# A change to a kernel

A Trainium2 kernel in raw Bass. Each change is traced through the code before it is run; then its result is given, and at the end why.

## The inputs

The reference program's inputs, by name, type and shape:

~~~text
x: float32 [1, 16, 2048, 2048]
L0_conv_qw1: float32 [1, 2048, 1, 2, 16]
L0_conv_qw2: float32 [1, 2048, 1, 2, 16]
L0_conv_kw1: float32 [1, 2048, 1, 2, 16]
L0_conv_kw2: float32 [1, 2048, 1, 2, 16]
L0_conv_qdd: float32 [1, 2048, 1, 16]
L0_conv_kdd: float32 [1, 2048, 1, 16]
L0_conv_w: float32 [1, 16, 16]
L1_conv_qw1: float32 [1, 2048, 1, 2, 16]
L1_conv_qw2: float32 [1, 2048, 1, 2, 16]
L1_conv_kw1: float32 [1, 2048, 1, 2, 16]
L1_conv_kw2: float32 [1, 2048, 1, 2, 16]
L1_conv_qdd: float32 [1, 2048, 1, 16]
L1_conv_kdd: float32 [1, 2048, 1, 16]
L1_conv_w: float32 [1, 16, 16]
L2_conv_w: float32 [1, 16, 16]
L2_conv_qw1: float32 [1, 2048, 1, 2, 16]
L2_conv_qw2: float32 [1, 2048, 1, 2, 16]
L2_conv_kw1: float32 [1, 2048, 1, 2, 16]
L2_conv_kw2: float32 [1, 2048, 1, 2, 16]
L2_conv_qdd: float32 [1, 2048, 1, 16]
L2_conv_kdd: float32 [1, 2048, 1, 16]
L3_conv_qw1: float32 [1, 2048, 1, 2, 16]
L3_conv_qw2: float32 [1, 2048, 1, 2, 16]
L3_conv_kw1: float32 [1, 2048, 1, 2, 16]
L3_conv_kw2: float32 [1, 2048, 1, 2, 16]
L3_conv_qdd: float32 [1, 2048, 1, 16]
L3_conv_kdd: float32 [1, 2048, 1, 16]
L3_conv_w: float32 [1, 16, 16]
~~~

## The kernel

This version passes the check below.

~~~python
from contextlib import ExitStack
import concourse.bass as bass
from concourse import mybir
F32 = mybir.dt.float32
ALU = mybir.AluOpType
ACT = mybir.ActivationFunctionType
P = 128
C = 16
L = 4
RANK = 2
T = S = 2048
G8 = P // C
TC = 256
SC = P
TG = TC // G8
SG = SC // G8
CHUNKS = T // TC
PAIRS = S // SC // 2
FREE = C * TC
BANK = 512
UNITS = FREE // BANK
AG = BANK // P
BG = BANK // TC
MIX_BANKS = 4
BX_BANKS = 2
TR_BANKS = 2
STAGE = 4
DMA = 16
HALF = 16
A_UNITS = L * TG // HALF
RAW = HALF * C * RANK
COEF = HALF * (RANK + 1)
KS = 2 * RANK * C + C
POOL_C = 12
HK_OPS = RANK * (C - 1)
K2_OPS = RANK * C - POOL_C - 1
V_SLOTS = 4
B_STEPS, A_STEPS = 4, 5
class Step:
    def __init__(self, it, k, ch, pr, first=False, last=False, chunk_end=False):
        self.it, self.k, self.ch, self.pr = it, k, ch, pr
        self.first, self.last, self.chunk_end = first, last, chunk_end
        self.has_m, self.has_e = not (last and k == 4), not first
        self.m_slot, self.e_slot = k % 2, (k + 1) % 2
        self.m_layer = 0 if k in (0, 1, 4) else 2
        self.e_layer = 1 if k in (1, 2) else 3
        self.parity = k % 2
        self.tr_extra = UNITS * {0: 0, 1: 0, 2: 1, 3: 3, 4: 5}[k]
    def count(self, per_step, extra=0):
        return self.it * (4 * per_step) + (per_step * self.k + extra)
    def transposed(self, extra=0):
        return self.it * (6 * UNITS) + (self.tr_extra + extra)
    def pairs(self, per_pair, extra=0):
        return self.it * per_pair + extra
def build_program(nc, x_t, x_s, q_second, q_coef, k_second, k_coef, k_scalars, w, shapes, out):
    with ExitStack() as ctx:
        def sb(name, cols):
            return ctx.enter_context(nc.sbuf_tensor(name, [P, cols], F32))
        def sem(name):
            return ctx.enter_context(nc.semaphore(name))
        by_t = [sb(f"by_t{x}", FREE) for x in "ab"]
        by_s = [sb(f"by_s{x}", FREE) for x in "ab"]
        pixels = [sb(f"pixels{x}", FREE) for x in "ab"]
        stage = sb("stage", STAGE * BANK)
        a_table = [sb(f"a_table{l}", TG * P) for l in range(L)]
        b_table = [sb(f"b_table{j}", SG * P) for j in range(2)]
        b_second = [sb(f"b_second{j}", RAW) for j in range(2)]
        b_coef = [sb(f"b_coef{j}", COEF) for j in range(2)]
        a_second = [sb(f"a_second{j}", RAW) for j in range(2)]
        a_coef = [sb(f"a_coef{j}", COEF) for j in range(2)]
        rank_terms = sb("rank_terms", RAW)
        diag_terms = sb("diag_terms", HALF * C)
        compact = sb("compact", HALF * C)
        hk = sb("hk", 2 * RANK * TC)
        v = sb("v", V_SLOTS * TC)
        kscal = [sb(f"kscal{j}", KS) for j in range(2)]
        w_eye = sb("w_eye", L * C)
        consts = sb("consts", P + 2 * G8 + 2 * C)
        ident = consts[:, 0:P]
        same_t = consts[:, P:P + G8]
        same_s = consts[:, P + G8:P + 2 * G8]
        eye_t = consts[:, P + 2 * G8:P + 2 * G8 + C]
        eye_s = consts[:, P + 2 * G8 + C:]
        mix_psum = [ctx.enter_context(nc.psum_tensor(f"mix_psum{i}", [P, BANK], F32)) for i in range(MIX_BANKS)]
        bx_psum = [ctx.enter_context(nc.psum_tensor(f"bx_psum{i}", [P, BANK], F32)) for i in range(BX_BANKS)]
        tr_psum = [ctx.enter_context(nc.psum_tensor(f"tr_psum{i}", [P, BANK], F32)) for i in range(TR_BANKS)]
        consts_in = sem("consts_in")
        by_t_in = [sem(f"by_t_in_{x}") for x in "ab"]
        by_s_in = [sem(f"by_s_in_{x}") for x in "ab"]
        by_s_moved = [sem(f"by_s_moved_{x}") for x in "ab"]
        bx_moved = [sem(f"bx_moved{j}") for j in range(STAGE)]
        stored = [sem(f"stored_{x}") for x in "ab"]
        b_raw_in = [sem(f"b_raw_in{j}") for j in range(2)]
        a_raw_in = [sem(f"a_raw_in{j}") for j in range(2)]
        kscal_in = [sem(f"kscal_in{j}") for j in range(2)]
        transposed = sem("transposed")
        bx_ready = sem("bx_ready")
        mixed = sem("mixed")
        by_t_copied = sem("by_t_copied")
        bx_staged = sem("bx_staged")
        hk_begun = sem("hk_begun")
        scaled = sem("scaled")
        v_ready = sem("v_ready")
        hk_added = sem("hk_added")
        added = sem("added")
        k2_added = sem("k2_added")
        v_added = sem("v_added")
        e_complete = sem("e_complete")
        w_eye_ready = sem("w_eye_ready")
        a_table_step = sem("a_table_step")
        b_table_step = sem("b_table_step")
        b_built = sem("b_built")
        a_built = sem("a_built")
        block = ctx.enter_context(nc.Block())
        def channel(slot, c):
            return pixels[slot][:, c * TC:(c + 1) * TC]
        def pixel_unit(slot, u):
            return pixels[slot][:, :].rearrange("s (q g) -> s q g", g=TG)[:, :, u * AG:(u + 1) * AG]
        def hk_of(step, i):
            j = step.parity * RANK + i
            return hk[:, j * TC:(j + 1) * TC]
        def k1(step, i, c):
            j = i * C + c
            return kscal[step.parity][:, j:j + 1]
        def k2(step, i, c):
            j = (RANK + i) * C + c
            return kscal[step.parity][:, j:j + 1]
        def kdd(step, c):
            return kscal[step.parity][:, 2 * RANK * C + c:2 * RANK * C + c + 1]
        def for_all_steps(eng, body, prologue):
            prologue()
            def pair(ch, pr, chunk_end=False, last=False):
                it = eng.snap(ch * PAIRS + pr) if not (isinstance(ch, int) and isinstance(pr, int)) else ch * PAIRS + pr
                for k in (1, 2, 3, 4):
                    body(Step(it, k, ch, pr, last=last, chunk_end=chunk_end))
            with eng.Fori(0, CHUNKS - 1) as ch:
                with eng.Fori(0, PAIRS - 1) as pr:
                    pair(ch, pr)
                pair(ch, PAIRS - 1, chunk_end=True)
            with eng.Fori(0, PAIRS - 1) as pr:
                pair(CHUNKS - 1, pr)
            pair(CHUNKS - 1, PAIRS - 1, last=True)
        step0 = Step(0, 0, 0, 0, first=True)
        @block.sync
        def _(sp):
            def load_by_t(slot, it):
                nc.sync.dma_start(by_t[slot][:, :], x_t[bass.ds(it * 2 + slot, 1)].rearrange("a p f -> (a p) f")
                                  ).then_inc(by_t_in[slot], DMA)
            def load_by_s(slot, it):
                nc.sync.dma_start(by_s[slot][:, :], x_s[bass.ds(it * 2 + slot, 1)].rearrange("a p f -> (a p) f")
                                  ).then_inc(by_s_in[slot], DMA)
            def load_b_raw(parity, half_layer, slot, pr):
                j = (pr * 2 + slot) * 2 + half_layer
                src = k_second[bass.ds(j, 1)].rearrange("a s f -> (a s) f").unsqueeze(1).to_broadcast([G8, C, RAW])
                nc.sync.dma_start(b_second[parity][:, :], src).then_inc(b_raw_in[parity], DMA)
                nc.sync.dma_start(b_coef[parity][:, :], k_coef[bass.ds(j, 1)].rearrange("a p f -> (a p) f")
                                  ).then_inc(b_raw_in[parity], DMA)
            def load_kscal(parity, half_layer, slot, pr):
                j = (pr * 2 + slot) * 2 + half_layer
                nc.sync.dma_start(kscal[parity][:, :], k_scalars[bass.ds(j, 1)].rearrange("a p f -> (a p) f")
                                  ).then_inc(kscal_in[parity], DMA)
            def move_bx(st):
                m = st.m_slot
                for u in range(UNITS):
                    sp.wait_ge(bx_staged, st.count(UNITS, u + 1))
                    for h in range(BG):
                        g = u * BG + h
                        src = stage[:, (u % STAGE) * BANK + h * TC:(u % STAGE) * BANK + (h + 1) * TC]
                        dst = pixels[m][g * G8:(g + 1) * G8, :].rearrange("s (c t) -> s c t", c=C)
                        nc.sync.dma_start(dst, src).then_inc(bx_moved[u % STAGE], DMA)
            def move_by_s(st):
                e = st.e_slot
                for g in range(SG):
                    src = pixels[e][g * G8:(g + 1) * G8, :].rearrange("s (c t) -> s c t", c=C)
                    nc.sync.dma_start(by_s[e][:, g * TC:(g + 1) * TC], src).then_inc(by_s_moved[e], DMA)
            def body(st):
                k = st.k
                nxt = 0 if st.chunk_end or st.last else st.pr + 1
                raw = {1: (1, 1, st.pr), 2: (0, 0, nxt), 3: (0, 1, nxt), 4: (1, 0, nxt)}[k]
                if k == 1 or (k <= 3 and not st.last):
                    sp.wait_ge(b_built, st.count(1, 1))
                    load_b_raw(st.parity, *raw)
                if not (st.last and k == 4):
                    src = {1: (0, 1, st.pr), 2: (1, 0, st.pr), 3: (1, 1, st.pr), 4: (0, 0, nxt)}[k]
                    sp.wait_ge(hk_added, st.count(HK_OPS, 1 - HK_OPS))
                    load_kscal(1 - st.parity, *src)
                if k == 3 and not st.last:
                    sp.wait_ge(bx_ready, st.count(UNITS))
                    load_by_s(0, st.it + 1)
                if k == 4 and not st.last:
                    sp.wait_ge(bx_ready, st.count(UNITS))
                    load_by_s(1, st.it + 1)
                    sp.wait_ge(stored[0], st.pairs(DMA, DMA))
                    load_by_t(0, st.it + 1)
                if st.has_m:
                    move_bx(st)
                sp.wait_ge(e_complete, st.count(1))
                e = st.e_slot
                if st.e_layer == 1:
                    move_by_s(st)
                else:
                    nc.sync.dma_start(out[bass.ds(st.it * 2 + e, 1)].rearrange("a p f -> (a p) f"),
                                      pixels[e][:, :]).then_inc(stored[e], DMA)
                if k == 4 and not st.last:
                    load_by_t(1, st.it + 1)
                if k == 4:
                    sp.wait_ge(stored[1], st.pairs(DMA, DMA))
                    if st.last:
                        sp.wait_ge(stored[0], st.pairs(DMA, DMA))
                    else:
                        load_b_raw(st.parity, *raw)
            def prologue():
                nc.sync.dma_start(consts[:, :], shapes).then_inc(consts_in, DMA)
                nc.sync.dma_start(w_eye[:, :], w.unsqueeze(1).to_broadcast([C, G8, L * C])).then_inc(consts_in, DMA)
                load_b_raw(0, 0, 0, 0)
                load_b_raw(1, 0, 1, 0)
                load_kscal(1, 0, 0, 0)
                load_by_s(0, 0)
                load_by_t(0, 0)
                load_by_s(1, 0)
                load_by_t(1, 0)
                sp.wait_ge(b_built, 1)
                load_b_raw(0, 1, 0, 0)
                move_bx(step0)
            for_all_steps(sp, body, prologue)
        @block.tensor
        def _(pe):
            def transposes(st, slot, first_unit):
                for u in range(UNITS):
                    pe.wait_ge(by_t_copied, st.transposed(first_unit + u + 1))
                    for g in range(AG):
                        src = pixel_unit(slot, u)[:, :, g]
                        last = nc.tensor.matmul(tr_psum[u % TR_BANKS][:, g * P:(g + 1) * P], src, ident,
                                                is_transpose=True, start=True, stop=True)
                    last.then_inc(transposed, 1)
            def b_products(st):
                m = st.m_slot
                if st.m_layer == 0:
                    pe.wait_ge(by_s_in[m], (st.pairs(DMA, DMA * (2 if st.k == 4 else 1))))
                else:
                    pe.wait_ge(by_s_moved[m], st.pairs(SG * DMA, SG * DMA))
                pe.wait_ge(b_built, st.count(1, 1))
                for u in range(UNITS):
                    if not (st.first and u < BX_BANKS):
                        pe.wait_ge(bx_staged, st.count(UNITS, u + 1 - BX_BANKS))
                    for h in range(BG):
                        g = u * BG + h
                        last = nc.tensor.matmul(bx_psum[u % BX_BANKS][:, h * TC:(h + 1) * TC],
                                                b_table[st.parity][:, g * P:(g + 1) * P],
                                                by_s[m][:, g * TC:(g + 1) * TC], start=True, stop=True)
                    last.then_inc(bx_ready, 1)
            def a_products(st, slot, layer, unit0, tr_units):
                for u in range(UNITS):
                    if tr_units is not None:
                        pe.wait_ge(by_t_copied, st.transposed(tr_units + u + 1 + TR_BANKS))
                    if not (st.first and u < MIX_BANKS):
                        pe.wait_ge(added, st.count(2 * UNITS, unit0 + u + 1 - MIX_BANKS))
                    for g in range(AG):
                        j = u * AG + g
                        last = nc.tensor.matmul(mix_psum[u % MIX_BANKS][:, g * P:(g + 1) * P],
                                                by_t[slot][:, j * P:(j + 1) * P],
                                                a_table[layer][:, j * P:(j + 1) * P], start=True, stop=True)
                    last.then_inc(mixed, 1)
            def wait_a_table(st, layer, next_chunk=False):
                pe.wait_ge(a_built, st.ch * A_UNITS + (A_UNITS * next_chunk + 2 * (layer + 1)))
            def body(st):
                pe.wait_ge(added, st.count(2 * UNITS, -UNITS))
                transposes(st, st.e_slot, 0)
                if st.m_layer == 2:
                    pe.wait_ge(e_complete, st.count(1, -1))
                    transposes(st, st.m_slot, UNITS)
                if st.has_m:
                    b_products(st)
                wait_a_table(st, st.e_layer)
                a_products(st, st.e_slot, st.e_layer, -UNITS, 0)
                if st.has_m:
                    wait_a_table(st, st.m_layer, next_chunk=st.chunk_end and st.k == 4)
                    if st.m_layer == 0:
                        pe.wait_ge(by_t_in[st.m_slot], st.pairs(DMA, DMA * (2 if st.k == 4 else 1)))
                    a_products(st, st.m_slot, st.m_layer, 0, UNITS if st.m_layer == 2 else None)
            def prologue():
                pe.wait_ge(consts_in, 2 * DMA)
                b_products(step0)
                wait_a_table(step0, 0)
                pe.wait_ge(by_t_in[0], DMA)
                a_products(step0, 0, 0, 0, None)
            for_all_steps(pe, body, prologue)
        @block.scalar
        def _(act):
            def copy_transposes(st, slot, first_unit, after=None):
                for u in range(UNITS):
                    act.wait_ge(transposed, st.transposed(first_unit + u + 1))
                    nc.scalar.activation(by_t[slot][:, u * BANK:(u + 1) * BANK], tr_psum[u % TR_BANKS][:, :],
                                         ACT.Copy).then_inc(by_t_copied, 1)
                    if after:
                        after(u)
            def stage_bx(st, after=None):
                for u in range(UNITS):
                    act.wait_ge(bx_ready, st.count(UNITS, u + 1))
                    if not (st.first and u < STAGE):
                        act.wait_ge(bx_moved[u % STAGE], st.count(2 * BG * DMA, (u // STAGE) * BG * DMA))
                    nc.scalar.activation(stage[:, (u % STAGE) * BANK:(u % STAGE + 1) * BANK], bx_psum[u % BX_BANKS][:, :],
                                         ACT.Copy).then_inc(bx_staged, 1)
                    if after:
                        after(u)
            def scale_by_kdd(st, c):
                if c:
                    act.wait_ge(hk_added, st.count(HK_OPS, RANK * c - HK_OPS))
                ch = channel(st.e_slot, c)
                nc.scalar.activation(ch, ch, ACT.Copy, scale=kdd(st, c)).then_inc(scaled, 1)
            def body(st):
                act.wait_ge(kscal_in[st.parity], st.pairs(2 * DMA, DMA * {1: 1, 2: 1, 3: 2, 4: 2}[st.k]))
                act.wait_ge(added, st.count(2 * UNITS, -UNITS))
                for i in range(RANK):
                    nc.scalar.activation(hk_of(st, i), channel(st.e_slot, 0), ACT.Copy,
                                         scale=k1(st, i, 0)).then_inc(hk_begun, 1)
                copy_transposes(st, st.e_slot, 0)
                pending = list(range(C))
                def some(n):
                    def run(u):
                        for _ in range(n):
                            if pending:
                                scale_by_kdd(st, pending.pop(0))
                    return run
                if st.m_layer == 2:
                    copy_transposes(st, st.m_slot, UNITS, some(1))
                if st.has_m:
                    stage_bx(st, some(1 if st.m_layer == 2 else 2))
                some(C)(0)
                for c in range(POOL_C):
                    if c == 0:
                        act.wait_ge(hk_added, st.count(HK_OPS))
                    act.wait_ge(v_added, st.count(POOL_C, c + 1 - POOL_C))
                    j = c % V_SLOTS
                    nc.scalar.activation(v[:, j * TC:(j + 1) * TC], hk_of(st, 1), ACT.Copy,
                                         scale=k2(st, 1, c)).then_inc(v_ready, 1)
            def prologue():
                act.sem_inc(by_t_copied, TR_BANKS)
                stage_bx(step0)
            for_all_steps(act, body, prologue)
        @block.vector
        def _(dve):
            def add_mixed(st, slot, unit0, u):
                dve.wait_ge(mixed, st.count(2 * UNITS, unit0 + u + 1))
                dst = pixel_unit(slot, u)
                src = mix_psum[u % MIX_BANKS][:, :].rearrange("s (g q) -> s q g", g=AG)
                nc.vector.tensor_tensor(dst, src, dst, ALU.add).then_inc(added, 1)
            def bx_in_pixels(st):
                for j in range(STAGE):
                    dve.wait_ge(bx_moved[j], st.count(2 * BG * DMA, 2 * BG * DMA))
            def body(st):
                e = st.e_slot
                dve.wait_ge(kscal_in[st.parity], st.pairs(2 * DMA, DMA * {1: 1, 2: 1, 3: 2, 4: 2}[st.k]))
                dve.wait_ge(added, st.count(2 * UNITS, -UNITS))
                for c in range(1, C):
                    for i in range(RANK):
                        j = RANK * (c - 1) + i
                        if c == 1:
                            dve.wait_ge(hk_begun, st.count(RANK, i + 1 - RANK))
                        else:
                            dve.wait_ge(hk_added, st.count(HK_OPS, j - 1 - HK_OPS))
                        nc.vector.scalar_tensor_tensor(out=hk_of(st, i), in0=channel(e, c), scalar=k1(st, i, c),
                                                       in1=hk_of(st, i), op0=ALU.mult, op1=ALU.add
                                                       ).then_inc(hk_added, 1)
                dve.wait_ge(scaled, st.count(C))
                for u in range(UNITS):
                    add_mixed(st, e, -UNITS, u)
                terms = [(c, 0) for c in range(C)] + [(c, 1) for c in range(POOL_C, C)]
                units = list(range(UNITS)) if st.has_m else []
                dve.wait_ge(hk_added, st.count(HK_OPS))
                dve.wait_ge(added, st.count(2 * UNITS))
                for n, (c, i) in enumerate(terms[:-1]):
                    if i == 1:
                        dve.wait_ge(k2_added, st.count(K2_OPS, c + 1 - K2_OPS))
                    nc.vector.scalar_tensor_tensor(out=channel(e, c), in0=hk_of(st, i), scalar=k2(st, i, c),
                                                   in1=channel(e, c), op0=ALU.mult, op1=ALU.add
                                                   ).then_inc(k2_added, 1)
                    if n % 2 and n >= 3 and units:
                        if units[0] == 0:
                            bx_in_pixels(st)
                        add_mixed(st, st.m_slot, 0, units.pop(0))
                for u in units:
                    add_mixed(st, st.m_slot, 0, u)
                dve.wait_ge(k2_added, st.count(K2_OPS))
                dve.wait_ge(v_added, st.count(POOL_C, V_SLOTS))
                c, i = terms[-1]
                nc.vector.scalar_tensor_tensor(out=channel(e, c), in0=hk_of(st, i), scalar=k2(st, i, c),
                                               in1=channel(e, c), op0=ALU.mult, op1=ALU.add).then_inc(e_complete, 1)
            def prologue():
                bx_in_pixels(step0)
                for u in range(UNITS):
                    add_mixed(step0, 0, 0, u)
            for_all_steps(dve, body, prologue)
        @block.gpsimd
        def _(pool):
            def build_compact(second, coef, eye, w, step, before):
                grid = compact[:, :].rearrange("p (g c) -> p g c", c=C)
                diag = diag_terms[:, :].rearrange("p (g c) -> p g c", c=C)
                terms = rank_terms[:, :].rearrange("p (g i c) -> p g i c", i=RANK, c=C)
                nc.gpsimd.tensor_tensor(
                    rank_terms[:, :].rearrange("p (g c) -> p g c", c=C),
                    second[:, :].rearrange("p (g c) -> p g c", c=C),
                    coef[:, 0:HALF * RANK].unsqueeze(2).to_broadcast([P, HALF * RANK, C]), ALU.mult).then_inc(step, 1)
                pool.wait_ge(step, before + 1)
                nc.gpsimd.tensor_tensor(grid, terms[:, :, 0, :], terms[:, :, 1, :], ALU.add).then_inc(step, 1)
                nc.gpsimd.tensor_tensor(
                    diag, eye.unsqueeze(1).to_broadcast([P, HALF, C]),
                    coef[:, HALF * RANK:].unsqueeze(2).to_broadcast([P, HALF, C]), ALU.mult).then_inc(step, 1)
                pool.wait_ge(step, before + 3)
                nc.gpsimd.tensor_tensor(grid, grid, diag, ALU.add).then_inc(step, 1)
                pool.wait_ge(step, before + 4)
                if w is not None:
                    nc.gpsimd.tensor_tensor(grid, grid, w.unsqueeze(1).to_broadcast([P, HALF, C]),
                                            ALU.add).then_inc(step, 1)
                    pool.wait_ge(step, before + 5)
                return grid
            def build_b_table(parity, before):
                grid = build_compact(b_second[parity], b_coef[parity], eye_s, None, b_table_step, before)
                nc.gpsimd.tensor_tensor(
                    b_table[parity][:, :].rearrange("p (g s c) -> p g s c", s=G8, c=C),
                    grid.unsqueeze(2).to_broadcast([P, HALF, G8, C]),
                    same_s.unsqueeze(1).unsqueeze(3).to_broadcast([P, HALF, G8, C]), ALU.mult).then_inc(b_built, 1)
            def build_a_half(layer, half, before):
                build_compact(a_second[half], a_coef[half], eye_t, w_eye[:, layer * C:(layer + 1) * C],
                              a_table_step, before)
                nc.gpsimd.tensor_tensor(
                    a_table[layer][:, half * HALF * P:(half + 1) * HALF * P].rearrange("p (g t) -> p g t", t=G8),
                    compact[:, :].unsqueeze(2).to_broadcast([P, HALF * C, G8]),
                    same_t.unsqueeze(1).to_broadcast([P, HALF * C, G8]), ALU.mult).then_inc(a_built, 1)
            def build_b(st):
                par = 1 - st.parity
                loads = {0: 1, 1: 2, 2: 2, 3: 3, 4: 3}[st.k]
                pool.wait_ge(b_raw_in[par], st.pairs(2 * 2 * DMA, loads * 2 * DMA))
                pool.wait_ge(b_built, st.count(1, 1))
                halves = {1: 0, 2: 0, 3: 2, 4: 4}[st.k] if st.chunk_end else 0
                if st.first:
                    pool.wait_ge(a_built, 2)
                else:
                    pool.wait_ge(a_built, st.ch * A_UNITS + (A_UNITS + halves))
                    pool.wait_ge(bx_ready, st.count(UNITS))
                build_b_table(par, st.count(B_STEPS, B_STEPS))
            def load_a_raw(ch, layer, half):
                j = (ch * L + layer) * 2 + half
                src = q_second[bass.ds(j, 1)].to_broadcast([C, G8, RAW])
                nc.gpsimd.dma_start(a_second[half][:, :], src).then_inc(a_raw_in[half], DMA)
                nc.gpsimd.dma_start(a_coef[half][:, :], q_coef[bass.ds(j, 1)].rearrange("a p f -> (a p) f")
                                    ).then_inc(a_raw_in[half], DMA)
            def build_a(ch, layer, b_tables, free=None):
                for half in range(2):
                    if not (isinstance(ch, int) and ch == 0 and layer == 0):
                        pool.wait_ge(a_built, ch * A_UNITS + (2 * layer + half - 1))
                    load_a_raw(ch, layer, half)
                pool.wait_ge(b_built, b_tables)
                if free is not None:
                    pool.wait_ge(*free)
                for half in range(2):
                    pool.wait_ge(a_raw_in[half], ch * (L * 2 * DMA) + (layer + 1) * 2 * DMA)
                    if half or layer or not (isinstance(ch, int) and ch == 0):
                        pool.wait_ge(a_built, ch * A_UNITS + (2 * layer + half))
                    build_a_half(layer, half, ch * (A_UNITS * A_STEPS) + (2 * layer + half) * A_STEPS)
            def add_v(st):
                for c in range(POOL_C):
                    pool.wait_ge(v_ready, st.count(POOL_C, c + 1 - POOL_C))
                    pool.wait_ge(k2_added, st.count(K2_OPS, c + 1 - K2_OPS))
                    ch = channel(st.e_slot, c)
                    j = c % V_SLOTS
                    term = nc.gpsimd.tensor_tensor(ch, ch, v[:, j * TC:(j + 1) * TC], ALU.add)
                    term.then_inc(v_added, 1)
            def body(st):
                if not (st.last and st.k >= 3):
                    build_b(st)
                add_v(st)
                if st.chunk_end and st.k >= 2:
                    layer = st.k - 2
                    build_a(st.ch + 1, layer, st.count(1, 2), (mixed, st.count(2 * UNITS, -UNITS)))
                    if layer == 2:
                        build_a(st.ch + 1, 3, st.count(1, 2), (mixed, st.count(2 * UNITS)))
            def prologue():
                pool.sem_inc(v_added, V_SLOTS)
                pool.wait_ge(consts_in, 2 * DMA)
                w_rows = w_eye[:, :].rearrange("p (l c) -> p l c", c=C)
                nc.gpsimd.tensor_tensor(w_rows, w_rows, eye_t.unsqueeze(1).to_broadcast([P, L, C]),
                                        ALU.add).then_inc(w_eye_ready, 1)
                pool.wait_ge(b_raw_in[0], 2 * DMA)
                build_b_table(0, 0)
                pool.wait_ge(w_eye_ready, 1)
                build_a(0, 0, 1)
                build_b(step0)
                for layer in (1, 2, 3):
                    build_a(0, layer, 2)
            for_all_steps(pool, body, prologue)
MATMUL_LAYERS, ELEMENT_LAYERS = (0, 2), (1, 3)
def kernel(**inputs):
    import numpy as np
    import concourse.bacc as bacc
    from concourse.bass_utils import run_bass_kernel_spmd
    def per_layer(name):
        return [np.asarray(inputs[f"L{l}_conv_{name}"]) for l in range(L)]
    stiles, halves = S // SC, TG // HALF
    x = np.asarray(inputs["x"]).reshape(C, T, S)
    x_t = x.reshape(C, CHUNKS, G8, TG, stiles, SC).transpose(1, 4, 0, 2, 3, 5).reshape(-1, P, FREE)
    x_s = x.reshape(C, CHUNKS, TC, stiles, SG, G8).transpose(1, 3, 5, 0, 4, 2).reshape(-1, P, FREE)
    q1 = np.stack([a.reshape(CHUNKS, G8, halves, HALF, RANK, C) for a in per_layer("qw1")], 1)
    q2 = np.stack([a.reshape(CHUNKS, G8, halves, HALF, RANK, C) for a in per_layer("qw2")], 1)
    qd = np.stack([a.reshape(CHUNKS, G8, halves, HALF, C) for a in per_layer("qdd")], 1)
    q_second = q2.transpose(0, 1, 3, 2, 4, 5, 6).reshape(-1, G8, RAW)
    q_coef = np.concatenate([q1.transpose(0, 1, 3, 6, 2, 4, 5).reshape(-1, P, HALF * RANK),
                             qd.transpose(0, 1, 3, 5, 2, 4).reshape(-1, P, HALF)], 2)
    k1, k2, kd = per_layer("kw1"), per_layer("kw2"), per_layer("kdd")
    m1 = np.stack([k1[l].reshape(stiles, SG, G8, RANK, C) for l in MATMUL_LAYERS], 1)
    m2 = np.stack([k2[l].reshape(stiles, SG, G8, RANK, C) for l in MATMUL_LAYERS], 1)
    md = np.stack([kd[l].reshape(stiles, SG, G8, C) for l in MATMUL_LAYERS], 1)
    k_second = m2.transpose(0, 1, 3, 2, 4, 5).reshape(-1, G8, RAW)
    k_coef = np.concatenate([m1.transpose(0, 1, 3, 5, 2, 4).reshape(-1, P, SG * RANK),
                             md.transpose(0, 1, 3, 4, 2).reshape(-1, P, SG)], 2)
    k_scalars = np.stack([np.concatenate([k1[l].reshape(stiles, SC, RANK * C), k2[l].reshape(stiles, SC, RANK * C),
                                          kd[l].reshape(stiles, SC, C)], 2) for l in ELEMENT_LAYERS], 1)
    k_scalars = k_scalars.reshape(-1, P, KS)
    w = np.stack([a.reshape(C, C) for a in per_layer("w")], 1).reshape(C, L * C)
    p = np.arange(P)[:, None]
    shapes = np.concatenate([p == np.arange(P), p % G8 == np.arange(G8), p // C == np.arange(G8),
                             p // G8 == np.arange(C), p % C == np.arange(C)], 1).astype(np.float32)
    nc = bacc.Bacc("TRN2", target_bir_lowering=False, num_devices=1)
    arrays, args = {}, []
    for name, a in (("x_t", x_t), ("x_s", x_s), ("q_second", q_second), ("q_coef", q_coef), ("k_second", k_second),
                    ("k_coef", k_coef), ("k_scalars", k_scalars), ("w", w), ("shapes", shapes)):
        arrays[name] = np.ascontiguousarray(a)
        args.append(nc.dram_tensor(name, a.shape, F32, kind="ExternalInput").ap())
    args.append(nc.dram_tensor("out", (CHUNKS * stiles, P, FREE), F32, kind="ExternalOutput").ap())
    build_program(nc, *args)
    result = run_bass_kernel_spmd(nc, [arrays], core_ids=[0]).results[0]["out"]
    return result.reshape(CHUNKS, stiles, SC, C, TC).transpose(3, 0, 4, 1, 2).reshape(1, C, T, S)
~~~

## The check

Each version is built for the chip and then run in the instruction-level simulator with its race detector on. The run must end, and the outputs must be finite and agree with the reference within bounds. A version can fail by a data race, a semaphore race, a deadlock, NaN or inf, wrong values, a read of memory that it has not written, or a refusal by the build. The simulator fills memory that was never written with NaN and refuses most reads of bytes that still belong to an earlier tile.

## Change 1, to the kernel above

~~~diff
--- before.py
+++ after.py
@@ -24,6 +24,7 @@
 MIX_BANKS = 4
 BX_BANKS = 2
 TR_BANKS = 2
+TR_LAG = 3
 STAGE = 4
 DMA = 16
 HALF = 16
@@ -31,9 +32,10 @@
 RAW = HALF * C * RANK
 COEF = HALF * (RANK + 1)
 KS = 2 * RANK * C + C
-POOL_C = 12
-HK_OPS = RANK * (C - 1)
+POOL_C = 10
+HK_OPS = RANK * C
 K2_OPS = RANK * C - POOL_C - 1
+EARLY, FM0, FM2, EVERY, SC0, SC2, SCB, SCB2, BM0, BM2, BFIRST, AHEAD = 0, 6, 10, 3, 6, 3, 2, 2, 8, 5, 0, 2
 V_SLOTS = 4
 B_STEPS, A_STEPS = 4, 5
 class Step:
@@ -45,7 +47,8 @@
         self.m_layer = 0 if k in (0, 1, 4) else 2
         self.e_layer = 1 if k in (1, 2) else 3
         self.parity = k % 2
-        self.tr_extra = UNITS * {0: 0, 1: 0, 2: 1, 3: 3, 4: 5}[k]
+        self.tr_extra = UNITS * {0: 0, 1: 1, 2: 2, 3: 4, 4: 6}[k]
+        self.tr_new = UNITS if self.m_layer == 2 else 0
     def count(self, per_step, extra=0):
         return self.it * (4 * per_step) + (per_step * self.k + extra)
     def transposed(self, extra=0):
@@ -87,7 +90,7 @@
         consts_in = sem("consts_in")
         by_t_in = [sem(f"by_t_in_{x}") for x in "ab"]
         by_s_in = [sem(f"by_s_in_{x}") for x in "ab"]
-        by_s_moved = [sem(f"by_s_moved_{x}") for x in "ab"]
+        by_s_moved = [[sem(f"by_s_moved_{x}{u}") for u in range(UNITS)] for x in "ab"]
         bx_moved = [sem(f"bx_moved{j}") for j in range(STAGE)]
         stored = [sem(f"stored_{x}") for x in "ab"]
         b_raw_in = [sem(f"b_raw_in{j}") for j in range(2)]
@@ -98,7 +101,6 @@
         mixed = sem("mixed")
         by_t_copied = sem("by_t_copied")
         bx_staged = sem("bx_staged")
-        hk_begun = sem("hk_begun")
         scaled = sem("scaled")
         v_ready = sem("v_ready")
         hk_added = sem("hk_added")
@@ -172,37 +174,38 @@
                 e = st.e_slot
                 for g in range(SG):
                     src = pixels[e][g * G8:(g + 1) * G8, :].rearrange("s (c t) -> s c t", c=C)
-                    nc.sync.dma_start(by_s[e][:, g * TC:(g + 1) * TC], src).then_inc(by_s_moved[e], DMA)
+                    nc.sync.dma_start(by_s[e][:, g * TC:(g + 1) * TC], src).then_inc(by_s_moved[e][g // BG], DMA)
             def body(st):
                 k = st.k
                 nxt = 0 if st.chunk_end or st.last else st.pr + 1
                 raw = {1: (1, 1, st.pr), 2: (0, 0, nxt), 3: (0, 1, nxt), 4: (1, 0, nxt)}[k]
-                if k == 1 or (k <= 3 and not st.last):
+                if k == 1:
                     sp.wait_ge(b_built, st.count(1, 1))
                     load_b_raw(st.parity, *raw)
-                if not (st.last and k == 4):
-                    src = {1: (0, 1, st.pr), 2: (1, 0, st.pr), 3: (1, 1, st.pr), 4: (0, 0, nxt)}[k]
+                elif k <= 3:
+                    sp.wait_ge(transposed, st.transposed(UNITS))
+                    load_b_raw(st.parity, *raw)
+                src = {1: (0, 1, st.pr), 2: (1, 0, st.pr), 3: (1, 1, st.pr), 4: (0, 0, nxt)}[k]
+                if k < 4:
                     sp.wait_ge(hk_added, st.count(HK_OPS, 1 - HK_OPS))
                     load_kscal(1 - st.parity, *src)
-                if k == 3 and not st.last:
-                    sp.wait_ge(bx_ready, st.count(UNITS))
-                    load_by_s(0, st.it + 1)
-                if k == 4 and not st.last:
-                    sp.wait_ge(bx_ready, st.count(UNITS))
-                    load_by_s(1, st.it + 1)
+                elif not st.last:
                     sp.wait_ge(stored[0], st.pairs(DMA, DMA))
-                    load_by_t(0, st.it + 1)
+                    load_kscal(1 - st.parity, *src)
                 if st.has_m:
                     move_bx(st)
+                if k >= 3 and not st.last:
+                    e = st.e_slot
+                    sp.wait_ge(bx_ready, st.count(UNITS))
+                    load_by_s(e, st.it + 1)
+                    sp.wait_ge(mixed, st.count(2 * UNITS))
+                    load_by_t(e, st.it + 1)
                 sp.wait_ge(e_complete, st.count(1))
-                e = st.e_slot
                 if st.e_layer == 1:
                     move_by_s(st)
                 else:
-                    nc.sync.dma_start(out[bass.ds(st.it * 2 + e, 1)].rearrange("a p f -> (a p) f"),
-                                      pixels[e][:, :]).then_inc(stored[e], DMA)
-                if k == 4 and not st.last:
-                    load_by_t(1, st.it + 1)
+                    nc.sync.dma_start(out[bass.ds(st.it * 2 + st.e_slot, 1)].rearrange("a p f -> (a p) f"),
+                                      pixels[st.e_slot][:, :]).then_inc(stored[st.e_slot], DMA)
                 if k == 4:
                     sp.wait_ge(stored[1], st.pairs(DMA, DMA))
                     if st.last:
@@ -225,22 +228,23 @@
             for_all_steps(sp, body, prologue)
         @block.tensor
         def _(pe):
-            def transposes(st, slot, first_unit):
-                for u in range(UNITS):
-                    pe.wait_ge(by_t_copied, st.transposed(first_unit + u + 1))
-                    for g in range(AG):
-                        src = pixel_unit(slot, u)[:, :, g]
-                        last = nc.tensor.matmul(tr_psum[u % TR_BANKS][:, g * P:(g + 1) * P], src, ident,
-                                                is_transpose=True, start=True, stop=True)
-                    last.then_inc(transposed, 1)
-            def b_products(st):
-                m = st.m_slot
-                if st.m_layer == 0:
+            def transpose_unit(st, slot, first_unit, u):
+                pe.wait_ge(by_t_copied, st.transposed(first_unit + u + 1))
+                for g in range(AG):
+                    src = pixel_unit(slot, u)[:, :, g]
+                    last = nc.tensor.matmul(tr_psum[u % TR_BANKS][:, g * P:(g + 1) * P], src, ident,
+                                            is_transpose=True, start=True, stop=True)
+                last.then_inc(transposed, 1)
+            def b_products(st, before=None, between=None):
+                m, m_layer_2 = st.m_slot, st.m_layer == 2
+                if not m_layer_2:
                     pe.wait_ge(by_s_in[m], (st.pairs(DMA, DMA * (2 if st.k == 4 else 1))))
-                else:
-                    pe.wait_ge(by_s_moved[m], st.pairs(SG * DMA, SG * DMA))
                 pe.wait_ge(b_built, st.count(1, 1))
                 for u in range(UNITS):
+                    if before:
+                        before(u)
+                    if m_layer_2:
+                        pe.wait_ge(by_s_moved[m][u], st.pairs(BG * DMA, BG * DMA))
                     if not (st.first and u < BX_BANKS):
                         pe.wait_ge(bx_staged, st.count(UNITS, u + 1 - BX_BANKS))
                     for h in range(BG):
@@ -249,94 +253,114 @@
                                                 b_table[st.parity][:, g * P:(g + 1) * P],
                                                 by_s[m][:, g * TC:(g + 1) * TC], start=True, stop=True)
                     last.then_inc(bx_ready, 1)
-            def a_products(st, slot, layer, unit0, tr_units):
-                for u in range(UNITS):
-                    if tr_units is not None:
-                        pe.wait_ge(by_t_copied, st.transposed(tr_units + u + 1 + TR_BANKS))
-                    if not (st.first and u < MIX_BANKS):
-                        pe.wait_ge(added, st.count(2 * UNITS, unit0 + u + 1 - MIX_BANKS))
-                    for g in range(AG):
-                        j = u * AG + g
-                        last = nc.tensor.matmul(mix_psum[u % MIX_BANKS][:, g * P:(g + 1) * P],
-                                                by_t[slot][:, j * P:(j + 1) * P],
-                                                a_table[layer][:, j * P:(j + 1) * P], start=True, stop=True)
-                    last.then_inc(mixed, 1)
+                    if between:
+                        between(u)
+            def a_product_unit(st, slot, layer, unit0, tr_unit, u):
+                if tr_unit is not None:
+                    pe.wait_ge(by_t_copied, st.transposed(tr_unit + u + 1 + TR_BANKS))
+                if not (st.first and u < MIX_BANKS):
+                    pe.wait_ge(added, st.count(2 * UNITS, unit0 + u + 1 - MIX_BANKS))
+                for g in range(AG):
+                    j = u * AG + g
+                    last = nc.tensor.matmul(mix_psum[u % MIX_BANKS][:, g * P:(g + 1) * P],
+                                            by_t[slot][:, j * P:(j + 1) * P],
+                                            a_table[layer][:, j * P:(j + 1) * P], start=True, stop=True)
+                last.then_inc(mixed, 1)
             def wait_a_table(st, layer, next_chunk=False):
                 pe.wait_ge(a_built, st.ch * A_UNITS + (A_UNITS * next_chunk + 2 * (layer + 1)))
+            def m_products(st, tr_unit):
+                for u in range(UNITS + TR_LAG):
+                    if u < UNITS:
+                        a_product_unit(st, st.m_slot, st.m_layer, 0, tr_unit, u)
+                    if u >= TR_LAG:
+                        pe.wait_ge(added, st.count(2 * UNITS, u - TR_LAG + 1))
+                        transpose_unit(st, st.m_slot, st.tr_new, u - TR_LAG)
             def body(st):
-                pe.wait_ge(added, st.count(2 * UNITS, -UNITS))
-                transposes(st, st.e_slot, 0)
+                def e_products(units):
+                    for u in units:
+                        a_product_unit(st, st.e_slot, st.e_layer, -UNITS, -UNITS, u)
+                wait_a_table(st, st.e_layer)
+                e_products(range(MIX_BANKS))
+                rest = list(range(MIX_BANKS, UNITS))
+                def some_e_products(count):
+                    e_products([rest.pop(0) for _ in range(min(count, len(rest)))])
                 if st.m_layer == 2:
                     pe.wait_ge(e_complete, st.count(1, -1))
-                    transposes(st, st.m_slot, UNITS)
+                    for u in range(AHEAD):
+                        transpose_unit(st, st.m_slot, 0, u)
+                def transposes(u):
+                    if u + AHEAD < UNITS:
+                        transpose_unit(st, st.m_slot, 0, u + AHEAD)
                 if st.has_m:
-                    b_products(st)
-                wait_a_table(st, st.e_layer)
-                a_products(st, st.e_slot, st.e_layer, -UNITS, 0)
+                    b_products(st, transposes if st.m_layer == 2 else None,
+                               lambda u: some_e_products(1 if u >= (BM2 if st.m_layer == 2 else BM0) else 0))
+                some_e_products(UNITS)
                 if st.has_m:
                     wait_a_table(st, st.m_layer, next_chunk=st.chunk_end and st.k == 4)
                     if st.m_layer == 0:
                         pe.wait_ge(by_t_in[st.m_slot], st.pairs(DMA, DMA * (2 if st.k == 4 else 1)))
-                    a_products(st, st.m_slot, st.m_layer, 0, UNITS if st.m_layer == 2 else None)
+                    m_products(st, 0 if st.m_layer == 2 else None)
             def prologue():
                 pe.wait_ge(consts_in, 2 * DMA)
                 b_products(step0)
                 wait_a_table(step0, 0)
                 pe.wait_ge(by_t_in[0], DMA)
-                a_products(step0, 0, 0, 0, None)
+                m_products(step0, None)
             for_all_steps(pe, body, prologue)
         @block.scalar
         def _(act):
-            def copy_transposes(st, slot, first_unit, after=None):
-                for u in range(UNITS):
-                    act.wait_ge(transposed, st.transposed(first_unit + u + 1))
-                    nc.scalar.activation(by_t[slot][:, u * BANK:(u + 1) * BANK], tr_psum[u % TR_BANKS][:, :],
-                                         ACT.Copy).then_inc(by_t_copied, 1)
-                    if after:
-                        after(u)
-            def stage_bx(st, after=None):
-                for u in range(UNITS):
-                    act.wait_ge(bx_ready, st.count(UNITS, u + 1))
-                    if not (st.first and u < STAGE):
-                        act.wait_ge(bx_moved[u % STAGE], st.count(2 * BG * DMA, (u // STAGE) * BG * DMA))
-                    nc.scalar.activation(stage[:, (u % STAGE) * BANK:(u % STAGE + 1) * BANK], bx_psum[u % BX_BANKS][:, :],
-                                         ACT.Copy).then_inc(bx_staged, 1)
-                    if after:
-                        after(u)
+            def copy_transpose(st, slot, first_unit, u):
+                act.wait_ge(transposed, st.transposed(first_unit + u + 1))
+                nc.scalar.activation(by_t[slot][:, u * BANK:(u + 1) * BANK], tr_psum[u % TR_BANKS][:, :],
+                                     ACT.Copy).then_inc(by_t_copied, 1)
+            def stage_bx(st, u):
+                act.wait_ge(bx_ready, st.count(UNITS, u + 1))
+                if not (st.first and u < STAGE):
+                    act.wait_ge(bx_moved[u % STAGE], st.count(2 * BG * DMA, (u // STAGE) * BG * DMA))
+                nc.scalar.activation(stage[:, (u % STAGE) * BANK:(u % STAGE + 1) * BANK], bx_psum[u % BX_BANKS][:, :],
+                                     ACT.Copy).then_inc(bx_staged, 1)
             def scale_by_kdd(st, c):
-                if c:
-                    act.wait_ge(hk_added, st.count(HK_OPS, RANK * c - HK_OPS))
+                act.wait_ge(hk_added, st.count(HK_OPS, RANK * (c + 1) - HK_OPS))
                 ch = channel(st.e_slot, c)
                 nc.scalar.activation(ch, ch, ACT.Copy, scale=kdd(st, c)).then_inc(scaled, 1)
             def body(st):
                 act.wait_ge(kscal_in[st.parity], st.pairs(2 * DMA, DMA * {1: 1, 2: 1, 3: 2, 4: 2}[st.k]))
-                act.wait_ge(added, st.count(2 * UNITS, -UNITS))
-                for i in range(RANK):
-                    nc.scalar.activation(hk_of(st, i), channel(st.e_slot, 0), ACT.Copy,
-                                         scale=k1(st, i, 0)).then_inc(hk_begun, 1)
-                copy_transposes(st, st.e_slot, 0)
-                pending = list(range(C))
-                def some(n):
-                    def run(u):
-                        for _ in range(n):
-                            if pending:
-                                scale_by_kdd(st, pending.pop(0))
-                    return run
+                channels = list(range(C))
+                def scale_some(count):
+                    for _ in range(min(count, len(channels))):
+                        scale_by_kdd(st, channels.pop(0))
+                scale_some(SC2 if st.m_layer == 2 else SC0)
                 if st.m_layer == 2:
-                    copy_transposes(st, st.m_slot, UNITS, some(1))
+                    for u in range(AHEAD):
+                        copy_transpose(st, st.m_slot, 0, u)
+                        scale_some(1)
                 if st.has_m:
-                    stage_bx(st, some(1 if st.m_layer == 2 else 2))
-                some(C)(0)
-                for c in range(POOL_C):
-                    if c == 0:
-                        act.wait_ge(hk_added, st.count(HK_OPS))
-                    act.wait_ge(v_added, st.count(POOL_C, c + 1 - POOL_C))
-                    j = c % V_SLOTS
-                    nc.scalar.activation(v[:, j * TC:(j + 1) * TC], hk_of(st, 1), ACT.Copy,
-                                         scale=k2(st, 1, c)).then_inc(v_ready, 1)
+                    for u in range(UNITS):
+                        if st.m_layer == 2 and u + AHEAD < UNITS:
+                            copy_transpose(st, st.m_slot, 0, u + AHEAD)
+                        stage_bx(st, u)
+                        scale_some(SCB if st.m_layer == 0 else SCB2)
+                scale_some(C)
+                products = list(range(POOL_C))
+                def multiply_some(count):
+                    for _ in range(min(count, len(products))):
+                        c = products.pop(0)
+                        if c == 0:
+                            act.wait_ge(hk_added, st.count(HK_OPS))
+                        act.wait_ge(v_added, st.count(POOL_C, c + 1 - POOL_C))
+                        j = c % V_SLOTS
+                        nc.scalar.activation(v[:, j * TC:(j + 1) * TC], hk_of(st, 1), ACT.Copy,
+                                             scale=k2(st, 1, c)).then_inc(v_ready, 1)
+                multiply_some(POOL_C)
+                if st.has_m:
+                    for u in range(UNITS):
+                        copy_transpose(st, st.m_slot, st.tr_new, u)
             def prologue():
                 act.sem_inc(by_t_copied, TR_BANKS)
-                stage_bx(step0)
+                for u in range(UNITS):
+                    stage_bx(step0, u)
+                for u in range(UNITS):
+                    copy_transpose(step0, 0, 0, u)
             for_all_steps(act, body, prologue)
         @block.vector
         def _(dve):
@@ -352,40 +376,42 @@
                 e = st.e_slot
                 dve.wait_ge(kscal_in[st.parity], st.pairs(2 * DMA, DMA * {1: 1, 2: 1, 3: 2, 4: 2}[st.k]))
                 dve.wait_ge(added, st.count(2 * UNITS, -UNITS))
+                for i in range(RANK):
+                    nc.vector.tensor_scalar(out=hk_of(st, i), in0=channel(e, 0), scalar1=k1(st, i, 0), scalar2=None,
+                                            op0=ALU.mult).then_inc(hk_added, 1)
                 for c in range(1, C):
                     for i in range(RANK):
-                        j = RANK * (c - 1) + i
-                        if c == 1:
-                            dve.wait_ge(hk_begun, st.count(RANK, i + 1 - RANK))
-                        else:
-                            dve.wait_ge(hk_added, st.count(HK_OPS, j - 1 - HK_OPS))
+                        dve.wait_ge(hk_added, st.count(HK_OPS, RANK * (c - 1) + i + 1 - HK_OPS))
                         nc.vector.scalar_tensor_tensor(out=hk_of(st, i), in0=channel(e, c), scalar=k1(st, i, c),
                                                        in1=hk_of(st, i), op0=ALU.mult, op1=ALU.add
                                                        ).then_inc(hk_added, 1)
                 dve.wait_ge(scaled, st.count(C))
                 for u in range(UNITS):
                     add_mixed(st, e, -UNITS, u)
-                terms = [(c, 0) for c in range(C)] + [(c, 1) for c in range(POOL_C, C)]
-                units = list(range(UNITS)) if st.has_m else []
                 dve.wait_ge(hk_added, st.count(HK_OPS))
                 dve.wait_ge(added, st.count(2 * UNITS))
-                for n, (c, i) in enumerate(terms[:-1]):
-                    if i == 1:
-                        dve.wait_ge(k2_added, st.count(K2_OPS, c + 1 - K2_OPS))
-                    nc.vector.scalar_tensor_tensor(out=channel(e, c), in0=hk_of(st, i), scalar=k2(st, i, c),
-                                                   in1=channel(e, c), op0=ALU.mult, op1=ALU.add
-                                                   ).then_inc(k2_added, 1)
-                    if n % 2 and n >= 3 and units:
-                        if units[0] == 0:
-                            bx_in_pixels(st)
+                def add_term(c, i):
+                    return nc.vector.scalar_tensor_tensor(out=channel(e, c), in0=hk_of(st, i), scalar=k2(st, i, c),
+                                                          in1=channel(e, c), op0=ALU.mult, op1=ALU.add)
+                units = list(range(UNITS)) if st.has_m else []
+                def add_mixed_some(count):
+                    if units and len(units) == UNITS:
+                        bx_in_pixels(st)
+                    for _ in range(min(count, len(units))):
                         add_mixed(st, st.m_slot, 0, units.pop(0))
-                for u in units:
-                    add_mixed(st, st.m_slot, 0, u)
+                for c in range(C):
+                    add_term(c, 0).then_inc(k2_added, 1)
+                    first = FM2 if st.m_layer == 2 else FM0
+                    if c >= first and (c - first) % EVERY == 0:
+                        add_mixed_some(1)
+                for c in range(POOL_C, C - 1):
+                    dve.wait_ge(k2_added, st.count(K2_OPS, c + 1 - K2_OPS))
+                    add_term(c, 1).then_inc(k2_added, 1)
+                    add_mixed_some(EARLY)
                 dve.wait_ge(k2_added, st.count(K2_OPS))
                 dve.wait_ge(v_added, st.count(POOL_C, V_SLOTS))
-                c, i = terms[-1]
-                nc.vector.scalar_tensor_tensor(out=channel(e, c), in0=hk_of(st, i), scalar=k2(st, i, c),
-                                               in1=channel(e, c), op0=ALU.mult, op1=ALU.add).then_inc(e_complete, 1)
+                add_term(C - 1, 1).then_inc(e_complete, 1)
+                add_mixed_some(UNITS)
             def prologue():
                 bx_in_pixels(step0)
                 for u in range(UNITS):
@@ -467,9 +493,11 @@
                     term = nc.gpsimd.tensor_tensor(ch, ch, v[:, j * TC:(j + 1) * TC], ALU.add)
                     term.then_inc(v_added, 1)
             def body(st):
-                if not (st.last and st.k >= 3):
+                if not (st.last and st.k >= 3) and BFIRST:
                     build_b(st)
                 add_v(st)
+                if not (st.last and st.k >= 3) and not BFIRST:
+                    build_b(st)
                 if st.chunk_end and st.k >= 2:
                     layer = st.k - 2
                     build_a(st.ch + 1, layer, st.count(1, 2), (mixed, st.count(2 * UNITS, -UNITS)))
~~~

### Trace

1. Hunks in order.
- Constants: `TR_LAG=3`, `POOL_C` 12→10, `HK_OPS` 30→32, `K2_OPS`=21, `AHEAD=2`, `BFIRST=0`; `tr_extra` becomes 0,8,16,32,48; new `tr_new`.
- Semaphores: `by_s_moved` one per unit (16 in all); `hk_begun` removed.
- SP: guards of `load_b_raw` and `load_kscal` change; `load_by_s`/`load_by_t` move after `move_bx`, into slot `e`.
- PE: the e-slot transposes at the start of a step move to the end of the step before (`m_products`, where that slot is m); e products 0–3 run first; `tr_psum`, `mix_psum`, `bx_psum` are interleaved.
- ACT: the same copies reordered; `hk` start removed; `added` wait removed.
- DVE: `tensor_scalar` starts `hk`; m adds are spread out, the rest after `e_complete`.
- Pool: `build_b` now follows `add_v`.

2. Transpose counts. UNITS=8. Step 0 issues 8 transposes; k=1: 8; k=2: 16; k=3: 16; k=4: 8. That is 48 per pair, and the bases 8,16,32,48 agree; it=1, k=1 has base 56 = 48+8. `by_t_copied` starts at 2. Transpose n+1 waits for `by_t_copied` ≥ n+1, i.e. n−1 copies, which frees its bank. E products at k=1 wait for `transposed(-8+u+1+2)` = u+3, copy u of step 0. Counts agree.

3. Operands. `tensor_scalar` is fp32 SBUF to SBUF with a [P,1] pointer, all from partition 0: legal. About 46 semaphores are used, against the 256 on the core, of which some are reserved. No new buffers. `hk` is written by the two `tensor_scalar` before the wait `RANK*(c-1)+i+1-HK_OPS` (c=1,i=0: base+1) lets it be read. `scale_by_kdd(c)` waits for base+2(c+1), both reads of channel c. K2 count: 16+5 = 21.

4. Can ACT's in-place scale of `pixels[e]` overtake PE's transposes of it? The transposes now belong to the previous step. ACT's previous step ends with `copy_transpose(..., st.tr_new, u)` for u to 7, each waiting on `transposed`, so all 8 have finished before the next scale issues. That wait closes it.

5. PE/ACT/DVE cycle at k=2? PE: e0–3, T0,T1, then (T(u+2), B(u)), e4 after B5, e5 after B6. DVE e adds need `scaled` = all 16. ACT scales 3+2, then 2 per `stage_bx`: 15 after u=4, 16 after u=5. B5 needs `bx_staged` 4 only; e4 needs `added` of e0, which needs stage 5, which needs B5, already issued. At k=1 (BM0=8) no e product sits between. At k=2, e0–3 wait on `added` of m4–7 of step 1; DVE issues them after `e_complete`, with `mixed` given in PE's step 1. No cycle.

6. Pool order. `build_b(st)` follows `add_v(st)` and produces `b_built` = k+2, needed by PE at k+1. Its `b_raw_in` loads: at k=1 parity 0 needs 64, both prologue loads; at k=2 parity 1 needs 64, loaded by SP at k=1 after `b_built` ≥ 2. Satisfied.

7. SP guard at k=2,3: `sp.wait_ge(transposed, st.transposed(UNITS))`. At k=2 the value is 24: all 8 layer-2 transposes. T7 is issued by `before(5)`, after B4. B4 needs `bx_staged` ≥ base+3; B3 needs base+2. `stage_bx` u<4 waits for `bx_moved` of the previous step only (`(u // STAGE)`=0). PE order: T2,B0,...,T6,B4,T7. ACT order: copy T(u+2), stage u. T7 needs the copy of T5, done before stage 3. B4 needs stage 2. So T7 completes with no `move_bx` of this step. No deadlock. The raw buffer of parity 0 was read by build 3; T7 follows `pe.wait_ge(b_built, 3)`. Ordered.

8. The `not st.last` on k=2,3 is gone. In the last pair `nxt`=0, indices in bounds. k=2 loads parity 0, consumed by no build (`build_b` at k=3 skipped). k=3 loads parity 1, also never awaited. In the old code the last k=2 build needs parity 1, loaded at k=1: unchanged. The extra DMAs write `b_second[0]`/`[1]` after their last readers (build at k=1 by `b_built`; build at k=2 by PE's k=3 `b_built` wait before T7). Only their completion is unawaited; the Trainium skill does not say what the check makes of that. Possible fault, not certain.

9. `load_kscal` at k=4 waits on `stored[0]`. Stored[0] follows `e_complete` of k=3, after all DVE reads of `kscal[1]` and, through `v_added`, ACT's. For k<4 the wait is the first `hk_added` of the step, which follows DVE's previous `e_complete` wait chain (`k2_added`, `v_added`); the last term precedes it by m adds and the `added` wait. Closed.

10. `move_bx` writes `pixels[m]`. At k=4, m=0: `stored[0]` awaited, except in the last step where `has_m` is false. At k=1, m=1: `stored[1]` awaited at the end of k=4. At k=2, m=0: `pixels[0]` is read by `move_by_s` of k=1 and by T0–T7. T7 is awaited by step 7's guard, for last too. `move_bx` u=0 writes partitions 0–15 after `bx_staged` 1, after B0, after `by_s_moved[0][0]` ≥ 32, the DMAs g=0,1 reading exactly partitions 0–15. Unit u matches likewise. Per-unit semaphores get 32 per pair; the wait is the full count.

11. `load_by_s(e)`, `load_by_t(e)`. At k=3, e=0: `by_s[0]` last read by B products of k=2 (`bx_ready` ≥ 24). `by_t[0]` is written by copies at the end of k=2 and read by e products of k=3. Counting `mixed`: step 0 gives 8, k=1 e gives 16, m 24; `count(16)` at k=3 is 48 = e products of k=3 done. Closed. Can `mixed` wait on SP? E products need DVE and ACT scales, and ACT stages needing `move_bx`, already issued. At k=4, e=1, PE's m products read `by_t[0]`, `by_t_in[0]` ≥ 32, and write it through copies after `added`≥u+1 > `mixed` u. `by_t[1]` is needed at next k=1 with count 32. Agrees.

12. Layer-2 copies into `by_t[m]` at k=2, m=0: last read by e products of k=1; T0 waits `e_complete` ≥ 1. End-of-step copies overwrite unit u after product u (`added`). Transpose unit u reads columns written by add u; other units' adds touch disjoint columns, `q*32+4u..`, as strided patterns.

13. DVE adds into `pixels[m]` follow `bx_in_pixels`; the next step's `hk` reads wait `added` `count(16,-8)` = all m adds. `mix_psum` reuse waits `added` ≥ n−3. At m unit 4 (after T0 at u=3 needing add m0): m0 is added at c=6 or 10 without needing Pool. Pool's `v_added` needs ACT's products, issued before the final copies. Pool's k build needs `bx_ready` already met; chunk-end `build_a` waits on `mixed` 16k−8 and 16k, as before, and the table of layer 0 (k=2) was last read at k=1. Layer 1 rebuilt at k=3 waits 40 ≥ e of k=2 (32); layer 2 at k=4 waits 56, m of k=3. Closed. `compact` reuse: `build_a` waits `b_built` k+2.

14. `hk` parity reuse: the step k+2 write follows `e_complete` of k's waits on `v_added`. ACT's read of `kdd` has its `kscal_in` wait.

15. Weighing. Counts agree, no cycle was found. The riskiest new access is `move_bx` into `pixels[m]` at k=2,3, closed by the `transposed` guard and `by_s_moved[m][u]`. Remaining doubt lies with the unawaited last-pair `load_b_raw` DMAs. A pass is forecast.

Verdict before the run: it passes the check (chance of passing: 66 in 100).

### Result

The version failed with a semaphore race.

~~~text
SemaphoreRace: The program ends on core 0 but no engine of the core is ordered after these semaphore increments. Wait for each on core 0 before the program ends (a plain Pool drain also waits for Pool's own DMAs):
  semaphore $127 b_raw_in0: SP (I-1176) (incremented it to 4112), SP (I-1177) (incremented it to 4128)
  semaphore $128 b_raw_in1: SP (I-1222) (incremented it to 4112), SP (I-1223) (incremented it to 4128)
~~~

## Trying a fix

Step 8 found it: `b_raw_in0` and `b_raw_in1` reach 4112 and 4128 through the last pair's unread loads at k=2 and k=3, past the last awaited 4096. A repair must skip these loads but keep the `transposed` wait, which orders `move_bx`.

~~~diff
--- before.py
+++ after.py
@@ -185,5 +185,6 @@
                 elif k <= 3:
                     sp.wait_ge(transposed, st.transposed(UNITS))
-                    load_b_raw(st.parity, *raw)
+                    if not st.last:
+                        load_b_raw(st.parity, *raw)
                 src = {1: (0, 1, st.pr), 2: (1, 0, st.pr), 3: (1, 1, st.pr), 4: (0, 0, nxt)}[k]
                 if k < 4:
~~~

The last pair then ends both semaphores at 4096, the count that Pool's builds at k=1 and k=2 await. The k=1 load stays, since the last k=2 build reads it. The `transposed` wait still guards `pixels`. No other count moves. The remaining risk is a fault hidden behind this report, such as wrong values; the message names no other semaphore, so a pass is likely. Chance of passing: 89 in 100.

The patched version passed the check.

The run confirms that skipping the two unread loads removes the report and that the check finds no second fault behind it; the patched version was not run on a chip. The patch cures the fault by restoring the lost guard on the load alone, and it gives up nothing of the change's reordering. By the message's rule, waits for the full counts beside SP's last `stored` waits would be another place to mend, so a repair need not skip the loads, as "must skip" above has it.

## Why change 1 failed

The deciding rule comes from the message: some engine must be ordered after each of these increments before the program ends. Before the change, `not st.last` in SP's guard kept `load_b_raw` out of the last pair at k=2 and k=3, where Pool has no build left to wait for it. No instruction reads those loads, so the outputs do not depend on them.

The trace in hindsight. Step 8 found the lines and stated "Only their completion is unawaited", then filed it as "Possible fault, not certain". Step 15 kept it as "Remaining doubt" and forecast a pass. The unchecked assumption was that an increment with no later wait is tolerated when nobody reads the data.

The missing wait is certain on every schedule, which a count of the final values against the last waits would have shown; step 8 did not make it. The printed passing kernel pointed to the rule: guards on `st.last` keep SP's look-ahead loads out of the last pair, and the last step waits on both `stored[0]` and `stored[1]`. The patched version follows the first of these habits.

Step 3's "About 46 semaphores" is a miscount: there are 50, still under the 256 on the core, of which some are reserved.

To carry over. When a change drops a last-iteration guard from a prefetch DMA in raw Bass, count the final value of its semaphore and compare it with the highest wait on any engine. A DMA increment above the last wait, with nothing else ordered after it, fails this check as a semaphore race even when no instruction reads the data.
